# A change to a kernel

A Trainium2 kernel in raw Bass. Each change is traced through the code before it is run; then its result is given, and at the end why.

## The inputs

From the reference program:

~~~python
kernel_name = 'mk_xattn_ffn_d2_seqx_r8_7a8386'
~~~

The reference program's inputs, by name, type and shape:

~~~text
x: float32 [8, 128, 128]
ctx_768: float32 [8, 128, 96]
L0_xattn_Wq: float32 [128, 512]
L0_xattn_Wk: float32 [96, 512]
L0_xattn_Wv: float32 [96, 512]
L0_xattn_Wo: float32 [512, 128]
L0_xattn_bo: float32 [128]
L0_ffn_Wg: float32 [128, 8]
L0_ffn_W1: float32 [8, 128, 256]
L0_ffn_W2: float32 [8, 128, 256]
L0_ffn_W3: float32 [8, 256, 128]
L1_xattn_Wq: float32 [128, 128]
L1_xattn_bq: float32 [128]
L1_xattn_Wk: float32 [96, 128]
L1_xattn_bk: float32 [128]
L1_xattn_Wv: float32 [96, 128]
L1_xattn_bv: float32 [128]
L1_xattn_Wo: float32 [128, 128]
L1_xattn_bo: float32 [128]
L1_ffn_k0: bool [256, 512]
L1_ffn_k1: bool [512, 512]
L1_ffn_k2: bool [512, 128]
L1_ffn_s0: float32 []
L1_ffn_s1: float32 []
L1_ffn_s2: float32 []
~~~

## The kernel

This version passes the check below. Parts that the changes do not touch are left out, as marked.

~~~python
from contextlib import ExitStack
import concourse.bass as bass
from concourse import mybir
F32 = mybir.dt.float32
F32R = mybir.dt.float32r
I32 = mybir.dt.int32
U32 = mybir.dt.uint32
U8 = mybir.dt.uint8
ALU = mybir.AluOpType
ACT = mybir.ActivationFunctionType
X = mybir.AxisListType.X
P = 128
NB = 8
NP = NB // 2
TG = 512
NT = NB * P // TG
C = 128
CK = 96
CK1 = CK + 1
H0, D0 = 8, 64
I0 = H0 * D0
NC0 = I0 // P
E = 8
HID = 256
NH = HID // P
H1, D1 = 16, 8
NG = 4
NS = 4
VW = 32
F1, F2 = 512, 512
EPS = 1e-5
RSQRT_SEED = 0x5F3759DF
def f32(ap):
    return ap.bitcast(F32)
def program(nc, a, out):
    with ExitStack() as ctx:
        def sb(name, shape, dt=F32):
            return ctx.enter_context(nc.sbuf_tensor(name, shape, dt))
        def sem(name):
            return ctx.enter_context(nc.semaphore(name))
        x_sb = sb("x_sb", [P, NB, C])
        ctx_sb = sb("ctx_sb", [P, NB, CK])
# ... lines 43 to 46 left out
        ctxT = sb("ctxT", [CK1, NB * P])
        ctxT_hi = sb("ctxT_hi", [CK1, NB * P], F32R)
        ctxT_lo = sb("ctxT_lo", [CK1, NB * P], F32R)
# ... lines 50 to 60 left out
        wq0, wk0, w12 = w_raw[:, 0, :], w_raw[0:CK, 1, :], w_raw
        wq0_hi = sb("wq0_hi", [C, I0], F32R)
        wq0_lo = sb("wq0_lo", [C, I0], F32R)
        wk0_hi = sb("wk0_hi", [CK1, I0], F32R)
        wk0_lo = sb("wk0_lo", [CK1, I0], F32R)
        wv0 = sb("wv0", [CK, I0])
        wo0 = sb("wo0", [P, NC0, C])
        bo0 = sb("bo0", [P, C])
        kT0 = sb("kT0", [P, NC0, NB * P])
        v0 = sb("v0", [P, NB, I0])
        qo = sb("qo", [P, 2, 2, 2 * I0])
        q_z = qo[:, 0].rearrange("p a (k n) -> p a k n", k=NC0)
        q0 = q_z[:, 0]
# ... lines 74 to 116 left out
        h_a = sb("h_a", [P, 2, NG, TG], F32R)
# ... lines 118 to 134 left out
        lgT = kT0[0:E, 3, :]
        v1 = v0[:, :, 0:C]
        v_a = qo[:, :, :, :].rearrange("p z a (b h d) -> p (z a b) h d", h=H1, d=VW)
        q_all = h_c[:, :, :, :].rearrange("p s k n -> p (s k n)").rearrange("p (g n) -> p g n", g=NG)
        top_w = probs[:, :, :, :].rearrange("p s h k -> p s (h k)")[:, :, 0:TG].rearrange("p s (g m) -> p s g m", g=NG)
        q_sh = h_a[:, 0, 0:2, :]
        p1T = probsT[:, :, :, :].rearrange("p a (r g) q -> p a r g q", r=2)
        h_b = k_st[:, :, :].rearrange("p (s g) (u n) -> p s (g u) n", s=2, u=2)
        D_ORDER = ([(0, 0, m) for m in range(4)] + [(1, 0, 0), (1, 0, 1), (1, 0, 2), (0, 1, 0), (0, 1, 1), (0, 1, 2),
# ... lines 144 to 147 left out
        ps = ctx.enter_context(nc.psum_tensor("ps", [P, 8, 512], F32))
        D_POOL = (0, 2, 8)
        D_BANK = (1, 0, 2, 3, 4, 5)
        ND = len(D_BANK)
        def lo_count(n):
            return sum((m in D_POOL) == (n in D_POOL) for m in range(n + 1))
        M0 = 6
        NK1 = 2 * NP
        LN_BANK = ((M0, 5), (4, M0 + 1), (3, M0 + 1), (0, M0 + 1))
        S_BANK, E_BANK, W_BANK = 0, 2, 4
        def q_bank(n):
            return n if n < NG else 5 + 2 * (n % 2)
        def t_bank(b):
            return 5 if b < NB - 1 else M0
        def o_cols(b):
            return (W_BANK, 0) if b < NB - 1 else (M0, P)
        ld_x, ld_ctx, ld_v0, ld_w0, ld_w1, ld_d = (sem(n) for n in ("ld_x", "ld_ctx", "ld_v0", "ld_w0", "ld_w1", "ld_d"))
        ld_up = [sem("ld_up0"), sem("ld_up1")]
        ld_down = [sem("ld_down0"), sem("ld_down1")]
        stored = sem("stored")
        const_ok, zeros_ok, split_w0, split_w1, masks = (sem(n) for n in (
            "const_ok", "zeros_ok", "split_w0", "split_w1", "masks"))
        pool_step = sem("pool_step")
        ctxT_ps, ctxT_f, ctxT_h, ctxT_ok = (sem(n) for n in ("ctxT_ps", "ctxT_f", "ctxT_h", "ctxT_ok"))
        k0_ps, k0_ok_a, k0_ok_v, v0_ps, v0_ok = (sem(n) for n in ("k0_ps", "k0_ok_a", "k0_ok_v", "v0_ps", "v0_ok"))
        ln_st, ln_mv, ln_nw, ln_seed, ln_rs, ln_nm, ln_xn, ln_ps, ln_hi, ln_lo = (sem(n) for n in (
            "ln_st", "ln_mv", "ln_nw", "ln_seed", "ln_rs", "ln_nm", "ln_xn", "ln_ps", "ln_hi", "ln_lo"))
        xb0, xb1 = sem("xb0"), sem("xb1")
        a_q_ps, a_qe, a_qo, a_s, a_max, a_exp, a_pt_ps, a_pt_v, a_pt_a, a_o, a_rs, a_norm, a_oT, a_wo, a_x = (
            sem("a_" + n) for n in ("q_ps", "qe", "qo", "s", "max", "exp", "pt_ps", "pt_v", "pt_a", "o", "rs", "norm",
                                    "oT", "wo", "x"))
# ... lines 179 to 189 left out
        A = a
        def stacked(ap):
            return ap[:, :].rearrange("c (h p d) -> c h p d", p=NS, d=D1)
        def repeated(ap):
            return ap[:, :].rearrange("c (h d) -> c h d", d=D1).unsqueeze(2).to_broadcast([ap.shape[0], H1, NS, D1])
        def row(ap, n):
            return ap.rearrange("(o c) -> o c", o=1).to_broadcast([n, ap.shape[0]])
        block = ctx.enter_context(nc.Block())
        @block.sync
        def _(sp):
            sp.dma_start(ctx_sb[:, :, :], A["ctx_768"].rearrange("b t c -> t b c")).then_inc(ld_ctx, 16)
            sp.dma_start(wv0[:, :], A["L0_xattn_Wv"]).then_inc(ld_v0, 16)
            sp.dma_start(x_sb[:, :, :], A["x"].rearrange("b t c -> t b c")).then_inc(ld_x, 16)
            for dst, src in ((wk0, A["L0_xattn_Wk"]), (wq0, A["L0_xattn_Wq"]),
                             (wo0[:, :, :], A["L0_xattn_Wo"].rearrange("(k p) c -> p k c", p=P)),
                             (bo0[:, :], row(A["L0_xattn_bo"], P)), (wg[:, :], A["L0_ffn_Wg"])):
                sp.dma_start(dst, src).then_inc(ld_w0, 16)
            for dst, src in ((wq1[:, :], A["L1_xattn_Wq"]), (wk1[0:CK, :], A["L1_xattn_Wk"]),
                             (wk1[CK:CK1, :], row(A["L1_xattn_bk"], 1)), (wv1[0:CK, :], A["L1_xattn_Wv"]),
                             (wv1[CK:CK1, :], row(A["L1_xattn_bv"], 1)), (bq1[:, :], row(A["L1_xattn_bq"], 2)),
                             (wo1[:, :], A["L1_xattn_Wo"]), (bo1[:, :], row(A["L1_xattn_bo"], P))):
                sp.dma_start(dst, src).then_inc(ld_w1, 16)
            for dst, src in ((k0_i[:, :, :], A["L1_ffn_k0"].rearrange("(k p) c -> p k c", p=P)),
                             (k1_i[:, :, :], A["L1_ffn_k1"].rearrange("(k p) c -> p k c", p=P)),
                             (k2_i[:, :, :], A["L1_ffn_k2"].rearrange("(k p) c -> p k c", p=P)),
                             (scale[:, 0:1], row(A["L1_ffn_s0"], P)), (scale[:, 1:2], row(A["L1_ffn_s1"], P)),
                             (scale[:, 2:3], row(A["L1_ffn_s2"], P))):
                sp.dma_start(dst, src).then_inc(ld_d, 16)
            def load_up(e, buf):
                sp.dma_start(w12[:, buf, 0:HID], A["L0_ffn_W1"][bass.ds(e, 1)].rearrange("o p h -> p (o h)")).then_inc(ld_up[buf], 16)
                sp.dma_start(w12[:, buf, HID:2 * HID], A["L0_ffn_W2"][bass.ds(e, 1)].rearrange("o p h -> p (o h)")).then_inc(ld_up[buf], 16)
            def load_down(e, buf):
                sp.dma_start(w3[:, buf, :, :], A["L0_ffn_W3"][bass.ds(e, 1)].rearrange("o (k p) c -> p (o k) c", p=P)).then_inc(ld_down[buf], 16)
            sp.wait_ge(split_w0, 2)
            for buf in range(2):
                load_up(buf, buf)
                load_down(buf, buf)
            with sp.Fori(1, E // 2) as i:
                for buf in range(2):
                    sp.wait_ge(b_lo, i * 2 + (buf - 1))
                    load_up(i * 2 + buf, buf)
                    sp.wait_ge(b_y, i * 4 + (2 * buf - 2))
                    load_down(i * 2 + buf, buf)
            for t in range(NT):
                sp.wait_ge(d_x, t + 1)
                sp.dma_start(out[t * 4:t * 4 + 4].rearrange("b t c -> t b c"),
                             fin[:, t, :].rearrange("p (b c) -> p b c", c=C)).then_inc(stored, 16)
            sp.wait_ge(stored, 16 * NT)
        @block.gpsimd
        def _(pool):
            step = [0]
            def chain(ins):
                step[0] += 1
                ins.then_inc(pool_step, 1)
                pool.wait_ge(pool_step, step[0])
            def ln_root(s, t):
                pool.wait_ge(ln_seed, s)
                bs = slice(4 * t, 4 * t + 4)
                v, y, h, z = ve[:, bs], rs[:, bs], nt[:, bs], nu[:, bs]
                chain(pool.tensor_tensor(h, y, y, ALU.mult))
                chain(pool.tensor_tensor(h, h, v, ALU.mult))
                chain(pool.tensor_scalar(z, h, -10.0 / 3, None, ALU.add))
                chain(pool.tensor_tensor(z, z, h, ALU.mult))
                chain(pool.tensor_scalar(z, z, 5.0, None, ALU.add))
                chain(pool.tensor_tensor(y, z, y, ALU.mult))
                chain(pool.tensor_tensor(h, y, y, ALU.mult))
                chain(pool.tensor_tensor(h, h, v, ALU.mult))
                chain(pool.tensor_scalar(h, h, -0.5 * 0.375 ** 3, 1.5 * 0.375, ALU.mult, ALU.add))
                pool.tensor_tensor(y, h, y, ALU.mult).then_inc(ln_rs, 1)
            def ln_scale(s, t):
                pool.wait_ge(ln_rs, s)
                for b in range(4 * t, 4 * t + 4):
                    pool.tensor_scalar(xn[:, b, :], x_sb[:, b, :], meanvar[:, b, 0:1], rs[:, b:b + 1],
                                       ALU.subtract, ALU.mult).then_inc(ln_xn, 1)
            pool.memset(f32(ones[:, :]), 1.0).then_inc(const_ok, 1)
            chain(pool.memset(ident[:, :], 0.0))
            chain(pool.memset(zero[:, :], 0.0))
            pool.affine_select(out=ident[:, :], in_=ident[:, :], compare_op=ALU.not_equal, fill=1.0, base=0,
                               pattern=[[-1, P]], channel_multiplier=1).then_inc(const_ok, 1)
            pool.wait_ge(const_ok, 2)
            pool.memset(ctxT[CK:CK1, :], 1.0).then_inc(const_ok, 1)
            pool.wait_ge(const_ok, 3)
            chain(pool.iota(iota_e[:, :, :], [[0, NB], [1, E]], base=0, channel_multiplier=0,
                            allow_small_or_imprecise_dtypes=True))
            pool.iota(row_i[:, :], [[0, 1]], base=0, channel_multiplier=1).then_inc(const_ok, 1)
            pool.wait_ge(ld_w0, 16 * 5)
            for w, hi, lo in ((wk0, wk0_hi, wk0_lo), (wq0, wq0_hi, wq0_lo)):
                rows = w.shape[0]
                chain(pool.tensor_copy(hi[0:rows, :], w))
                pool.tensor_tensor(lo[0:rows, :], w, f32(hi[0:rows, :]), ALU.subtract).then_inc(split_w0, 1)
            pool.wait_ge(ld_x, 16)
            for b in range(NB):
                pool.wait_ge(ln_xn, b + 1)
                pool.tensor_tensor(x_sb[:, b, :], x_sb[:, b, :], bo0[:, :], ALU.add).then_inc(xb0, 1)
            pool.wait_ge(ld_w1, 16 * 8)
            def split_repeated(w, hi, lo):
                chain(pool.tensor_copy(stacked(hi), repeated(w)))
                chain(pool.tensor_tensor(stacked(lo), repeated(w), stacked(f32(hi)), ALU.subtract))
                chain(pool.memset(stacked(f32(hi))[:, :, NS - 1, :], 0.0))
                pool.memset(stacked(f32(lo))[:, :, NS - 1, :], 0.0).then_inc(split_w1, 1)
            pool.wait_ge(k0_ps, NC0 * NT)
            split_repeated(wk1, wk1_hi, wk1_lo)
            pool.wait_ge(split_w1, 1)
# ... lines 293 to 295 left out
            def split_expert(e, buf):
# ... lines 297 to 301 left out
                pool.wait_ge(b_hi, e + 1)
                pool.tensor_tensor(w12_lo[:, buf, :], w12[:, buf, :], f32(w12_hi[:, buf, :]), ALU.subtract).then_inc(b_lo, 1)
            split_expert(0, 0)
            split_expert(1, 1)
            pool.wait_ge(ld_d, 16 * 6)
            pool.tensor_scalar(d1_w[:, :, :], k1_u[:, :, :], 2.0, -1.0, ALU.mult, ALU.add).then_inc(d_w, 1)
            pool.tensor_scalar(d2_w[:, :, :], k2_u[:, :, :], 2.0, -1.0, ALU.mult, ALU.add).then_inc(d_w, 1)
            pool.wait_ge(a_q_ps, 2 * NP)
            split_repeated(wq1, wq1_hi, wq1_lo)
            ln_root(1, 0)
# ... lines 312 to 317 left out
            chain(pool.memset(v_a[:, :, :, D1:D1 + 1], 1.0))
            pool.wait_ge(v1_ok, NT)
            pool.tensor_copy(v_a[:, :, :, 0:D1], v1.rearrange("p b (h d) -> p b h d", d=D1)).then_inc(c_v, 1)
            for b in range(NB):
                if b == 4:
                    ln_root(2, 1)
                    pool.wait_ge(ln_rs, 2)
                    chain(pool.tensor_tensor(nm[:, 4:NB], meanvar[:, 4:NB, 0], rs[:, 4:NB], ALU.mult))
                    pool.tensor_scalar(nm[:, 4:NB], nm[:, 4:NB], -1.0, None, ALU.mult).then_inc(ln_nm, 1)
                pool.wait_ge(ln_xn, 2 * NB + b + 1)
                pool.tensor_tensor(x_sb[:, b, :], x_sb[:, b, :], bo1[:, :], ALU.add).then_inc(xb1, 1)
            ln_root(3, 0)
            ln_scale(3, 0)
            for n in D_POOL:
# ... lines 332 to 334 left out
                h = h_at[layer, t]
                pool.tensor_tensor(h[:, 1, m, :], relu[:, n % ND, :], f32(h[:, 0, m, :]), ALU.subtract).then_inc(d_lo_p, 1)
        @block.tensor
        def _(pe):
            def keep_clock(n, bank):
                for _ in range(2 * n):
                    pe.matmul(ps[:, bank, 0:P], ones[:, 0:1].to_broadcast([P, P]), ones[:, :], start=True, stop=True)
            def split3(dst, w_hi, w_lo, x_hi, x_lo, start=True, stop=True):
                pe.matmul(dst, w_hi, x_hi, start=start, stop=False)
                pe.matmul(dst, w_hi, x_lo, start=False, stop=False)
                return pe.matmul(dst, w_lo, x_hi, start=False, stop=stop)
            def ln_transposes(s, t):
                for k in range(4):
                    pe.wait_ge(ln_xn, NB * s + 4 * t + k + 1)
                    ins = pe.transpose(ps[:, LN_BANK[s][t], k * P:(k + 1) * P], xn[:, 4 * t + k, :], ident[:, :])
                ins.then_inc(ln_ps, 1)
            pe.wait_ge(const_ok, 1)
            keep_clock(8, 7)
            pe.wait_ge(const_ok, 2)
            pe.wait_ge(ld_ctx, 16)
            for b in range(NB):
                ins = pe.transpose(ps[0:CK, b // 4, (b % 4) * P:(b % 4 + 1) * P], ctx_sb[:, b, :], ident[:, :])
                if b % 4 == 3:
                    ins.then_inc(ctxT_ps, 1)
            pe.wait_ge(ld_v0, 16)
            for b in range(NB):
                pe.wait_ge(ctxT_f, b // 4 + 1)
                if b >= 2:
                    pe.wait_ge(v0_ok, b - 1)
                pe.matmul(ps[:, 4 + b % 2, :], ctxT[0:CK, b * P:(b + 1) * P], wv0[:, :],
                          start=True, stop=True).then_inc(v0_ps, 1)
            def k0_keys(t, k, bank):
                sl = slice(t * TG, (t + 1) * TG)
                split3(ps[:, bank, :], wk0_hi[0:CK, k * P:(k + 1) * P], wk0_lo[0:CK, k * P:(k + 1) * P],
                       ctxT_hi[0:CK, sl], ctxT_lo[0:CK, sl]).then_inc(k0_ps, 1)
            pe.wait_ge(split_w0, 1)
            pe.wait_ge(ctxT_ok, 1)
            for k in range(NC0):
                k0_keys(0, k, k)
                if k == 0:
                    ln_transposes(0, 0)
                if k == 2:
                    pe.wait_ge(v0_ok, NB)
                    ln_transposes(0, 1)
            pe.wait_ge(split_w0, 2)
            def a_queries(p):
                for m in range(2):
                    for k in (2 * m, 2 * m + 1):
                        ins = split3(ps[:, M0 + m, (k % 2) * 2 * P:(k % 2 + 1) * 2 * P],
                                     wq0_hi[:, k * P:(k + 1) * P], wq0_lo[:, k * P:(k + 1) * P],
                                     xT_hi[:, bass.ds(p * 2 * P, 2 * P)], xT_lo[:, bass.ds(p * 2 * P, 2 * P)])
                    ins.then_inc(a_q_ps, 1)
            def a_scores(p, j):
                for h in range(H0):
                    if j == 0 and h % 4 == 0:
                        pe.wait_ge(a_qe if h == 0 else a_qo, p + 1)
                    rows, k = slice(h % 2 * D0, (h % 2 + 1) * D0), h // 2
                    b = p * 2 + j
                    ins = pe.matmul(ps[:, 2 * j + h % 2, k * P:(k + 1) * P], q0[rows, k, j * P:(j + 1) * P],
                                    kT0[rows, k, b * P:(b + 1) * P], start=True, stop=True)
                ins.then_inc(a_s, 1)
            def a_probs_turn(p, j):
                pe.wait_ge(a_norm, p * 2 + j + 1)
                if j == 1:
                    pe.wait_ge(a_pt_a, p * 3 + 2)
                elif isinstance(p, int) and p == 0:
                    pe.wait_ge(k0_ok_v, 3)
                    pe.wait_ge(k0_ok_a, 3)
                for h in range(H0):
                    ins = pe.transpose(ps[:, 4 + h // 4, (h % 4) * P:(h % 4 + 1) * P], probs[:, j, h, :], ident[:, :])
                ins.then_inc(a_pt_ps, 1)
            def a_values(p, j):
                for h in range(H0):
                    if j == 1 and h == 0:
                        pe.wait_ge(a_pt_v, p + 1)
                    elif h % 4 == 0:
                        pe.wait_ge(a_pt_a, p * 3 + (2 * j + h // 4 + 1 - j))
                    rows = slice(h % 2 * D0, (h % 2 + 1) * D0)
                    ins = pe.matmul(ps[rows, M0 + j, (h // 2) * P:(h // 2 + 1) * P], v0[:, p * 2 + j, h * D0:(h + 1) * D0],
                                    probsT[:, j, h, :], start=True, stop=True)
                ins.then_inc(a_o, 1)
            def a_out(p, j, last):
                bank = (M0 if last else 4) + j
                pe.wait_ge(a_oT, p * 2 + j + 1)
                for k in range(NC0):
                    ins = pe.matmul(ps[:, bank, 0:C], oT[:, j, k * P:(k + 1) * P], wo0[:, k, :],
                                    start=(k == 0), stop=(k == NC0 - 1))
                ins.then_inc(a_wo, 1)
            def a_step(p, first, last):
                if not last:
                    if first:
                        pe.wait_ge(k0_ok_v, 5)
                    a_queries(p + 1)
                    if not first:
                        pe.wait_ge(a_x, p * 2)
                    a_probs_turn(p, 0)
                    a_scores(p + 1, 0)
                else:
                    pe.wait_ge(a_x, p * 2)
                    a_probs_turn(p, 0)
                    for t in range(NT):
                        for b in range(4):
                            bs = (4 * t + b) * P
                            ins = pe.matmul(ps[:, t, b * C:(b + 1) * C], ctxT[:, bs:bs + P], wv1[:, :],
                                            start=True, stop=True)
                        ins.then_inc(v1_ps, 1)
                a_probs_turn(p, 1)
                a_values(p, 0)
                if not last:
                    a_scores(p + 1, 1)
                a_values(p, 1)
                if last:
                    ln_transposes(1, 0)
                a_out(p, 0, last)
                a_out(p, 1, last)
            pe.wait_ge(ln_lo, 1)
            pe.wait_ge(ln_hi, 1)
            a_queries(0)
            pe.wait_ge(ctxT_ok, NT)
            k0_keys(1, 0, 4)
            pe.wait_ge(k0_ok_a, 2)
            pe.wait_ge(k0_ok_v, 2)
            a_scores(0, 0)
            pe.wait_ge(ln_lo, NT)
            pe.wait_ge(ln_hi, NT)
            k0_keys(1, 1, 5)
            a_scores(0, 1)
            k0_keys(1, 2, M0)
            k0_keys(1, 3, M0 + 1)
            a_step(0, True, False)
            for p in range(1, NP - 1):
                a_step(p, False, False)
            a_step(NP - 1, False, True)
# ... lines 468 to 474 left out
            def gate_logits(t):
                split3(ps[0:E, 5 - t, :], wg_hi[:, :], wg_lo[:, :],
                       xT_hi[:, t * TG:(t + 1) * TG], xT_lo[:, t * TG:(t + 1) * TG]).then_inc(g_T, 1)
            def b_hidden(q, buf, t, chunks=range(NH)):
                for c in chunks:
# ... lines 480 to 483 left out
                    for half, bank, s in ((0, c, b_h), (HID, 2 + c, b_g)):
                        w = slice(half + c * P, half + (c + 1) * P)
                        split3(ps[:, bank, :], w12_hi[:, buf, w], w12_lo[:, buf, w],
                               xT_hi[:, sl], xT_lo[:, sl]).then_inc(s, 1)
            def b_down(q, slot, buf, i):
                pe.wait_ge(ld_down[buf], i * 16 + 16)
# ... lines 490 to 704 left out
        def _(act):
            def table(function):
                act.activation(warm[:, :], zero[:, :], function)
            def ln_hi_copy(s, t):
                act.wait_ge(ln_ps, NT * s + t + 1)
                sl = slice(t * TG, (t + 1) * TG)
                act.activation(xT_hi[:, sl], ps[:, LN_BANK[s][t], :], ACT.Copy).then_inc(ln_hi, 1)
            for t in range(NT):
                act.wait_ge(ctxT_ps, t + 1)
                act.activation(ctxT[0:CK, t * TG:(t + 1) * TG], ps[0:CK, t, :], ACT.Copy).then_inc(ctxT_f, 1)
            act.wait_ge(const_ok, 3)
            act.wait_ge(ctxT_f, NT)
            for b in range(NB):
                act.wait_ge(v0_ps, b + 1)
                act.activation(v0[:, b, :], ps[:, 4 + b % 2, :], ACT.Copy).then_inc(v0_ok, 1)
                if b < NT:
                    sl = slice(b * TG, (b + 1) * TG)
                    act.activation(ctxT_hi[:, sl], ctxT[:, sl], ACT.Copy).then_inc(ctxT_h, 1)
            ln_hi_copy(0, 0)
            for k in (0, 2):
                act.wait_ge(k0_ps, k + 1)
                act.activation(kT0[:, k, 0:TG], ps[:, k, :], ACT.Copy).then_inc(k0_ok_a, 1)
            ln_hi_copy(0, 1)
            def a_query_copy(n):
                act.wait_ge(a_q_ps, n + 2)
                act.activation(q0[:, 2:4, :], ps[:, M0 + 1, :].rearrange("p (k t) -> p k t", k=2), ACT.Copy,
                               scale=D0 ** -0.5).then_inc(a_qo, 1)
            def a_exp_heads(p, j):
                act.wait_ge(a_max, p * 2 + j + 1)
                for h in range(H0):
                    ins = act.activation(probs[:, j, h, :], ps[:, 2 * j + h % 2, (h // 2) * P:(h // 2 + 1) * P], ACT.Exp,
                                         bias=negmax[:, j, h:h + 1], scale=1.0, accum_out=sums[:, j, h:h + 1])
                ins.then_inc(a_exp, 1)
            def a_oT_copy(p, j):
                act.wait_ge(a_o, p * 2 + j + 1)
                act.activation(oT[:, j, :], ps[:, M0 + j, :], ACT.Copy).then_inc(a_oT, 1)
            def a_probsT_copy(p, j):
                act.wait_ge(a_pt_ps, p * 2 + j + 1)
                for m in range(j, 2):
                    act.activation(probsT[:, j, 4 * m:4 * m + 4, :].rearrange("p h k -> p (h k)"), ps[:, 4 + m, :],
                                   ACT.Copy).then_inc(a_pt_a, 1)
            def a_step(p, last):
                if not last:
                    a_query_copy(p * 2 + 2)
                a_probsT_copy(p, 0)
                a_probsT_copy(p, 1)
                if not last:
                    a_exp_heads(p + 1, 0)
                a_oT_copy(p, 0)
                a_oT_copy(p, 1)
                if last:
                    for k in range(NT):
                        act.wait_ge(v1_ps, k + 1)
                        act.activation(v1[:, 4 * k:4 * k + 4, :], ps[:, k, :].rearrange("p (b c) -> p b c", c=C),
                                       ACT.Copy).then_inc(v1_ok, 1)
                    ln_hi_copy(1, 0)
                else:
                    a_exp_heads(p + 1, 1)
            a_query_copy(0)
            act.wait_ge(k0_ps, NC0 + 1)
            act.activation(kT0[:, 0, TG:2 * TG], ps[:, 4, :], ACT.Copy).then_inc(k0_ok_a, 1)
            a_exp_heads(0, 0)
            a_exp_heads(0, 1)
            with act.Fori(0, NP - 1) as p:
                a_step(p, False)
            a_step(NP - 1, True)
            table(ACT.Silu)
            def b_silu_step(q):
                for c in range(NH):
                    v = q * NH + c
                    act.wait_ge(b_h, v + 1)
                    if not (isinstance(q, int) and q == 0):
                        act.wait_ge(b_u, v - 1)
                    act.activation(silu[:, c, :], ps[:, c, :], ACT.Silu).then_inc(b_silu, 1)
            def k1_signed(i, m):
                act.wait_ge(k1_ps, i * 2 + (m + 1))
                act.activation(part[:, m, :], ps[:, M0 + m, :], ACT.Copy, scale=sign[:, 1:2]).then_inc(k1_part, 1)
            def gate_copy(t):
                act.wait_ge(g_T, t + 1)
                act.activation(lgT[:, t * TG:(t + 1) * TG], ps[0:E, 5 - t, :], ACT.Copy).then_inc(g_lT, 1)
            b_silu_step(0)
            ln_hi_copy(1, 1)
# ... lines 787 to 816 left out
            def c_exp_half(b, a):
                act.wait_ge(c_st, 2 * b + a + 1)
                act.activation(p1T[:, a, :, :, :].rearrange("p r g q -> p r (g q)"), ps[:, E_BANK:E_BANK + 2, :], ACT.Exp,
                               scale=D1 ** -0.5).then_inc(c_exp, 1)
# ... lines 821 to 877 left out
        def _(dve):
            nwt = [0]
            def ln_stats(b):
                dve.bn_stats(stats[:, b:b + 1, :].rearrange("p o s -> p (o s)") if isinstance(b, int) else
                             stats[:, bass.ds(b, 1), :].rearrange("p o s -> p (o s)"),
                             x_sb[:, b, :] if isinstance(b, int) else
                             x_sb[:, bass.ds(b, 1), :].rearrange("p o c -> p (o c)")).then_inc(ln_st, 1)
            def newton(ins):
                nwt[0] += 1
                ins.then_inc(ln_nw, 1)
                dve.wait_ge(ln_nw, nwt[0])
# ... lines 889 to 892 left out
            def ln_guess(s, t):
# ... lines 894 to 899 left out
                return ins
            def ln_seed_pool(s, t):
                ln_guess(s, t).then_inc(ln_seed, 1)
            def ln_root(s, t):
                bs = slice(4 * t, 4 * t + 4)
                newton(ln_guess(s, t))
                newton(dve.tensor_tensor(nt[:, bs], rs[:, bs], rs[:, bs], ALU.mult))
                newton(dve.tensor_tensor(nu[:, bs], nt[:, bs], ve[:, bs], ALU.mult))
                newton(dve.scalar_tensor_tensor(nt[:, bs], nu[:, bs], -10.0 / 3, nu[:, bs], ALU.add, ALU.mult))
                newton(dve.scalar_tensor_tensor(rs[:, bs], nt[:, bs], 5.0, rs[:, bs], ALU.add, ALU.mult))
                newton(dve.tensor_tensor(nt[:, bs], rs[:, bs], rs[:, bs], ALU.mult))
                newton(dve.scalar_tensor_tensor(nu[:, bs], nt[:, bs], -0.5 * 0.375 ** 3, ve[:, bs], ALU.mult, ALU.mult))
                newton(dve.scalar_tensor_tensor(rs[:, bs], nu[:, bs], 1.5 * 0.375, rs[:, bs], ALU.add, ALU.mult))
            def ln_scale(t):
                for b in range(4 * t, 4 * t + 4):
                    dve.tensor_scalar(xn[:, b, :], x_sb[:, b, :], meanvar[:, b, 0:1], rs[:, b:b + 1],
                                      ALU.subtract, ALU.mult).then_inc(ln_xn, 1)
            def ln_low(s, t):
                dve.wait_ge(ln_hi, NT * s + t + 1)
                sl = slice(t * TG, (t + 1) * TG)
                dve.tensor_tensor(xT_lo[:, sl], ps[:, LN_BANK[s][t], :], f32(xT_hi[:, sl]), ALU.subtract).then_inc(ln_lo, 1)
            dve.wait_ge(ld_x, 16)
            for b in range(NB):
                ln_stats(b)
            ln_root(0, 0)
            ln_scale(0)
            for t in range(NT):
                dve.wait_ge(ctxT_h, t + 1)
                sl = slice(t * TG, (t + 1) * TG)
                dve.tensor_tensor(ctxT_lo[:, sl], ctxT[:, sl], f32(ctxT_hi[:, sl]), ALU.subtract).then_inc(ctxT_ok, 1)
            ln_root(0, 1)
            ln_scale(1)
            def k0_copy(t, k, bank):
                dve.wait_ge(k0_ps, NC0 * t + k + 1)
                dve.tensor_copy(kT0[:, k, t * TG:(t + 1) * TG], ps[:, bank, :]).then_inc(k0_ok_v, 1)
            ln_low(0, 0)
            k0_copy(0, 1, 1)
            k0_copy(0, 3, 3)
            def small_weights():
                dve.wait_ge(ld_d, 16 * 6)
                dve.tensor_tensor(d0_w[:, :], k0_u[:, 0, :], k0_u[:, 1, :], ALU.subtract).then_inc(d_w, 1)
                dve.tensor_scalar(scale2[:, :], scale[:, :], 2.0, None, ALU.mult).then_inc(masks, 1)
                dve.wait_ge(masks, 1)
                dve.tensor_scalar(scale2[:, 0:1], scale2[:, 0:1], 2.0, None, ALU.mult).then_inc(masks, 1)
                dve.wait_ge(ld_w0, 16 * 5)
                dve.tensor_copy(wg_hi[:, :], wg[:, :]).then_inc(masks, 1)
                dve.wait_ge(masks, 3)
                dve.tensor_tensor(wg_lo[:, :], wg[:, :], f32(wg_hi[:, :]), ALU.subtract).then_inc(masks, 1)
            def stack_masks():
                dve.wait_ge(const_ok, 4)
                dve.tensor_scalar(bit_i[:, 0:1], row_i[:, :], 4, 1, ALU.logical_shift_right, ALU.bitwise_and).then_inc(masks, 1)
                dve.tensor_scalar(bit_i[:, 1:2], row_i[:, :], 3, 3, ALU.logical_shift_right, ALU.bitwise_and).then_inc(masks, 1)
# ... lines 952 to 958 left out
                dve.wait_ge(masks, 10)
                dve.wait_ge(ld_w1, 16 * 8)
                dve.tensor_scalar(bq1_r[:, :], bq1[:, :], sign[0:2, 2:3], None, ALU.mult).then_inc(masks, 1)
                dve.wait_ge(masks, 11)
# ... lines 963 to 966 left out
            def a_query_copy(n):
                dve.wait_ge(a_q_ps, n + 1)
                dve.tensor_scalar(q0[:, 0:2, :], ps[:, M0, :].rearrange("p (k t) -> p k t", k=2), D0 ** -0.5, None,
                                  ALU.mult).then_inc(a_qe, 1)
            def a_rowmax(p, j):
                dve.wait_ge(a_s, p * 2 + j + 1)
                dve.tensor_reduce(negmax[:, j, :].rearrange("p (h a) -> p a h", a=2),
                                  ps[:, 2 * j:2 * j + 2, :].rearrange("p a (h k) -> p a h k", k=P),
                                  X, ALU.max, negate=True).then_inc(a_max, 1)
            def a_probsT_copy(p):
                dve.wait_ge(a_pt_ps, p * 2 + 2)
                dve.tensor_copy(probsT[:, 1, 0:4, :].rearrange("p h k -> p (h k)"), ps[:, 4, :]).then_inc(a_pt_v, 1)
            def a_normalise(p, j):
                dve.wait_ge(a_exp, p * 2 + j + 1)
                dve.reciprocal(rsum[:, j, :], sums[:, j, :]).then_inc(a_rs, 1)
                dve.wait_ge(a_rs, p * 2 + j + 1)
                dve.tensor_tensor(probs[:, j, :, :], probs[:, j, :, :],
                                  rsum[:, j, :].unsqueeze(2).to_broadcast([P, H0, P]), ALU.mult).then_inc(a_norm, 1)
            def a_residual(p, j, last):
                dve.wait_ge(a_wo, p * 2 + j + 1)
                xs = x_sb[:, bass.ds(p * 2 + j, 1), :].rearrange("p o c -> p (o c)")
                dve.tensor_tensor(xs, ps[:, (M0 if last else 4) + j, 0:C], xs, ALU.add).then_inc(a_x, 1)
            def a_step(p, first, last):
                if not last:
                    a_query_copy(p * 2 + 2)
                if last:
                    ln_seed_pool(1, 0)
                a_normalise(p, 1)
                if not last:
                    a_rowmax(p + 1, 0)
                    a_probsT_copy(p)
                if not first:
                    for j in range(2):
                        dve.wait_ge(a_x, p * 2 + (j - 1))
                        ln_stats(p * 2 + (j - 2))
                if last:
                    a_probsT_copy(p)
                    dve.wait_ge(ln_rs, 1)
                    ln_scale(0)
                else:
                    a_rowmax(p + 1, 1)
                    a_normalise(p + 1, 0)
                a_residual(p, 0, last)
                if last:
                    ln_low(1, 0)
                a_residual(p, 1, last)
            a_query_copy(0)
            ln_low(0, 1)
            small_weights()
            a_rowmax(0, 0)
            k0_copy(1, 1, 5)
            a_rowmax(0, 1)
            k0_copy(1, 2, M0)
            k0_copy(1, 3, M0 + 1)
            a_normalise(0, 0)
            dve.wait_ge(xb0, NB)
            a_step(0, True, False)
            with dve.Fori(1, NP - 1) as p:
                a_step(p, False, False)
# ... lines 1026 to 1211 left out
_INS = ['x', 'ctx_768', 'L0_xattn_Wq', 'L0_xattn_Wk', 'L0_xattn_Wv', 'L0_xattn_Wo', 'L0_xattn_bo', 'L0_ffn_Wg',
# ... lines 1213 to 1215 left out
def kernel(**inputs):
# ... lines 1217 to 1222 left out
    for name in _INS:
# ... lines 1224 to 1228 left out
        args[name] = nc.dram_tensor(f"in_{name}", v.shape, _mybir.dt.from_np(v.dtype), kind="ExternalInput").ap()
    shape = inputs['x'].shape
    out = nc.dram_tensor("out_0", shape, _mybir.dt.float32, kind="ExternalOutput").ap()
# ... lines 1232 to 1235 left out
~~~

## The check

Each version is built for the chip and then run in the instruction-level simulator with its race detector on. The run must end, and the outputs must be finite and agree with the reference within bounds. A version can fail by a data race, a semaphore race, a deadlock, NaN or inf, wrong values, a read of memory that it has not written, or a refusal by the build. The simulator fills memory that was never written with NaN and refuses most reads of bytes that still belong to an earlier tile. The race detector takes semaphore waits and drains, with what follows from them, as order. Queue order serves between TensorE's matmuls and transposes, except in the row-tile case below; on another engine it does not order a compute instruction's write after an earlier compute instruction's read, whatever the distance. It also counts as data races, when nothing orders them, two engines on one PSUM bank and 32-partition quadrant, reads included; two matmuls from different row tiles of one tiling mode into one bank and quadrant; and two Pool instructions in which different Q7 cores both read or both write the same 16 partitions, the cores being counted from each operand's start partition. A wait on an engine's compute instruction covers its earlier compute instructions. Most reads of SBUF or PSUM bytes last written under another tensor's name are refused, padding included.

## Change 1, to the kernel above

~~~diff
--- before.py
+++ after.py
@@ -135,6 +135,7 @@
         lgT = kT0[0:E, 3, :]
         v1 = v0[:, :, 0:C]
         v_a = qo[:, :, :, :].rearrange("p z a (b h d) -> p (z a b) h d", h=H1, d=VW)
+        wv0_hi, wv0_lo = h_a[0:CK, 0, 2, :], h_a[0:CK, 0, 3, :]
         q_all = h_c[:, :, :, :].rearrange("p s k n -> p (s k n)").rearrange("p (g n) -> p g n", g=NG)
         top_w = probs[:, :, :, :].rearrange("p s h k -> p s (h k)")[:, :, 0:TG].rearrange("p s (g m) -> p s g m", g=NG)
         q_sh = h_a[:, 0, 0:2, :]
@@ -153,7 +154,7 @@
             return sum((m in D_POOL) == (n in D_POOL) for m in range(n + 1))
         M0 = 6
         NK1 = 2 * NP
-        LN_BANK = ((M0, 5), (4, M0 + 1), (3, M0 + 1), (0, M0 + 1))
+        LN_BANK = ((M0, M0), (4, M0 + 1), (3, M0 + 1), (0, M0 + 1))
         S_BANK, E_BANK, W_BANK = 0, 2, 4
         def q_bank(n):
             return n if n < NG else 5 + 2 * (n % 2)
@@ -161,7 +162,8 @@
             return 5 if b < NB - 1 else M0
         def o_cols(b):
             return (W_BANK, 0) if b < NB - 1 else (M0, P)
-        ld_x, ld_ctx, ld_v0, ld_w0, ld_w1, ld_d = (sem(n) for n in ("ld_x", "ld_ctx", "ld_v0", "ld_w0", "ld_w1", "ld_d"))
+        ld_x, ld_ctx, ld_k0, ld_v0, ld_q0, ld_w0, ld_w1, ld_d = (
+            sem("ld_" + n) for n in ("x", "ctx", "k0", "v0", "q0", "w0", "w1", "d"))
         ld_up = [sem("ld_up0"), sem("ld_up1")]
         ld_down = [sem("ld_down0"), sem("ld_down1")]
         stored = sem("stored")
@@ -169,7 +171,8 @@
             "const_ok", "zeros_ok", "split_w0", "split_w1", "masks"))
         pool_step = sem("pool_step")
         ctxT_ps, ctxT_f, ctxT_h, ctxT_ok = (sem(n) for n in ("ctxT_ps", "ctxT_f", "ctxT_h", "ctxT_ok"))
-        k0_ps, k0_ok_a, k0_ok_v, v0_ps, v0_ok = (sem(n) for n in ("k0_ps", "k0_ok_a", "k0_ok_v", "v0_ps", "v0_ok"))
+        k0_ps, k0_ok_a, k0_ok_v, v0_ps, v0_ok_a, v0_ok_v = (
+            sem(n) for n in ("k0_ps", "k0_ok_a", "k0_ok_v", "v0_ps", "v0_ok_a", "v0_ok_v"))
         ln_st, ln_mv, ln_nw, ln_seed, ln_rs, ln_nm, ln_xn, ln_ps, ln_hi, ln_lo = (sem(n) for n in (
             "ln_st", "ln_mv", "ln_nw", "ln_seed", "ln_rs", "ln_nm", "ln_xn", "ln_ps", "ln_hi", "ln_lo"))
         xb0, xb1 = sem("xb0"), sem("xb1")
@@ -197,11 +200,16 @@
         block = ctx.enter_context(nc.Block())
         @block.sync
         def _(sp):
-            sp.dma_start(ctx_sb[:, :, :], A["ctx_768"].rearrange("b t c -> t b c")).then_inc(ld_ctx, 16)
+            def load_half(dst, src, t, done):
+                sp.dma_start(dst[:, 4 * t:4 * t + 4, :], src[4 * t:4 * t + 4].rearrange("b t c -> t b c")).then_inc(done, 16)
+            sp.dma_start(wk0, A["L0_xattn_Wk"]).then_inc(ld_k0, 16)
+            for t in range(NT):
+                load_half(ctx_sb, A["ctx_768"], t, ld_ctx)
             sp.dma_start(wv0[:, :], A["L0_xattn_Wv"]).then_inc(ld_v0, 16)
-            sp.dma_start(x_sb[:, :, :], A["x"].rearrange("b t c -> t b c")).then_inc(ld_x, 16)
-            for dst, src in ((wk0, A["L0_xattn_Wk"]), (wq0, A["L0_xattn_Wq"]),
-                             (wo0[:, :, :], A["L0_xattn_Wo"].rearrange("(k p) c -> p k c", p=P)),
+            load_half(x_sb, A["x"], 0, ld_x)
+            sp.dma_start(wq0, A["L0_xattn_Wq"]).then_inc(ld_q0, 16)
+            load_half(x_sb, A["x"], 1, ld_x)
+            for dst, src in ((wo0[:, :, :], A["L0_xattn_Wo"].rearrange("(k p) c -> p k c", p=P)),
                              (bo0[:, :], row(A["L0_xattn_bo"], P)), (wg[:, :], A["L0_ffn_Wg"])):
                 sp.dma_start(dst, src).then_inc(ld_w0, 16)
             for dst, src in ((wq1[:, :], A["L1_xattn_Wq"]), (wk1[0:CK, :], A["L1_xattn_Wk"]),
@@ -220,7 +228,7 @@
                 sp.dma_start(w12[:, buf, HID:2 * HID], A["L0_ffn_W2"][bass.ds(e, 1)].rearrange("o p h -> p (o h)")).then_inc(ld_up[buf], 16)
             def load_down(e, buf):
                 sp.dma_start(w3[:, buf, :, :], A["L0_ffn_W3"][bass.ds(e, 1)].rearrange("o (k p) c -> p (o k) c", p=P)).then_inc(ld_down[buf], 16)
-            sp.wait_ge(split_w0, 2)
+            sp.wait_ge(split_w0, 3)
             for buf in range(2):
                 load_up(buf, buf)
                 load_down(buf, buf)
@@ -243,7 +251,7 @@
                 ins.then_inc(pool_step, 1)
                 pool.wait_ge(pool_step, step[0])
             def ln_root(s, t):
-                pool.wait_ge(ln_seed, s)
+                pool.wait_ge(ln_seed, s + 1)
                 bs = slice(4 * t, 4 * t + 4)
                 v, y, h, z = ve[:, bs], rs[:, bs], nt[:, bs], nu[:, bs]
                 chain(pool.tensor_tensor(h, y, y, ALU.mult))
@@ -257,7 +265,7 @@
                 chain(pool.tensor_scalar(h, h, -0.5 * 0.375 ** 3, 1.5 * 0.375, ALU.mult, ALU.add))
                 pool.tensor_tensor(y, h, y, ALU.mult).then_inc(ln_rs, 1)
             def ln_scale(s, t):
-                pool.wait_ge(ln_rs, s)
+                pool.wait_ge(ln_rs, s + 1)
                 for b in range(4 * t, 4 * t + 4):
                     pool.tensor_scalar(xn[:, b, :], x_sb[:, b, :], meanvar[:, b, 0:1], rs[:, b:b + 1],
                                        ALU.subtract, ALU.mult).then_inc(ln_xn, 1)
@@ -267,17 +275,22 @@
             pool.affine_select(out=ident[:, :], in_=ident[:, :], compare_op=ALU.not_equal, fill=1.0, base=0,
                                pattern=[[-1, P]], channel_multiplier=1).then_inc(const_ok, 1)
             pool.wait_ge(const_ok, 2)
-            pool.memset(ctxT[CK:CK1, :], 1.0).then_inc(const_ok, 1)
-            pool.wait_ge(const_ok, 3)
             chain(pool.iota(iota_e[:, :, :], [[0, NB], [1, E]], base=0, channel_multiplier=0,
                             allow_small_or_imprecise_dtypes=True))
             pool.iota(row_i[:, :], [[0, 1]], base=0, channel_multiplier=1).then_inc(const_ok, 1)
-            pool.wait_ge(ld_w0, 16 * 5)
-            for w, hi, lo in ((wk0, wk0_hi, wk0_lo), (wq0, wq0_hi, wq0_lo)):
-                rows = w.shape[0]
-                chain(pool.tensor_copy(hi[0:rows, :], w))
-                pool.tensor_tensor(lo[0:rows, :], w, f32(hi[0:rows, :]), ALU.subtract).then_inc(split_w0, 1)
-            pool.wait_ge(ld_x, 16)
+            for loaded, w, hi, lo in ((ld_k0, wk0, wk0_hi[0:CK, :], wk0_lo[0:CK, :]), (ld_v0, wv0[:, :], wv0_hi, wv0_lo),
+                                      (ld_q0, wq0, wq0_hi[:, :], wq0_lo[:, :])):
+                pool.wait_ge(loaded, 16)
+                chain(pool.tensor_copy(hi, w))
+                pool.tensor_tensor(lo, w, f32(hi), ALU.subtract).then_inc(split_w0, 1)
+            pool.wait_ge(split_w0, 3)
+            chain(pool.memset(ctxT[CK:CK1, :], 1.0))
+            chain(pool.memset(f32(ctxT_hi[CK:CK1, :]), 1.0))
+            pool.memset(f32(ctxT_lo[CK:CK1, :]), 0.0).then_inc(const_ok, 1)
+            pool.wait_ge(ld_x, 16 * NT)
+            ln_root(0, 1)
+            ln_scale(0, 1)
+            pool.wait_ge(ld_w0, 16 * 3)
             for b in range(NB):
                 pool.wait_ge(ln_xn, b + 1)
                 pool.tensor_tensor(x_sb[:, b, :], x_sb[:, b, :], bo0[:, :], ALU.add).then_inc(xb0, 1)
@@ -321,7 +334,7 @@
             for b in range(NB):
                 if b == 4:
                     ln_root(2, 1)
-                    pool.wait_ge(ln_rs, 2)
+                    pool.wait_ge(ln_rs, 3)
                     chain(pool.tensor_tensor(nm[:, 4:NB], meanvar[:, 4:NB, 0], rs[:, 4:NB], ALU.mult))
                     pool.tensor_scalar(nm[:, 4:NB], nm[:, 4:NB], -1.0, None, ALU.mult).then_inc(ln_nm, 1)
                 pool.wait_ge(ln_xn, 2 * NB + b + 1)
@@ -351,32 +364,36 @@
             pe.wait_ge(const_ok, 1)
             keep_clock(8, 7)
             pe.wait_ge(const_ok, 2)
-            pe.wait_ge(ld_ctx, 16)
             for b in range(NB):
+                if b % 4 == 0:
+                    pe.wait_ge(ld_ctx, 16 * (b // 4 + 1))
                 ins = pe.transpose(ps[0:CK, b // 4, (b % 4) * P:(b % 4 + 1) * P], ctx_sb[:, b, :], ident[:, :])
                 if b % 4 == 3:
                     ins.then_inc(ctxT_ps, 1)
-            pe.wait_ge(ld_v0, 16)
-            for b in range(NB):
-                pe.wait_ge(ctxT_f, b // 4 + 1)
-                if b >= 2:
-                    pe.wait_ge(v0_ok, b - 1)
-                pe.matmul(ps[:, 4 + b % 2, :], ctxT[0:CK, b * P:(b + 1) * P], wv0[:, :],
-                          start=True, stop=True).then_inc(v0_ps, 1)
+            keep_clock(2, 7)
             def k0_keys(t, k, bank):
                 sl = slice(t * TG, (t + 1) * TG)
                 split3(ps[:, bank, :], wk0_hi[0:CK, k * P:(k + 1) * P], wk0_lo[0:CK, k * P:(k + 1) * P],
                        ctxT_hi[0:CK, sl], ctxT_lo[0:CK, sl]).then_inc(k0_ps, 1)
+            def v0_values(b):
+                sl = slice(b * P, (b + 1) * P)
+                if b >= 2:
+                    pe.wait_ge(v0_ok_a, b - 1)
+                split3(ps[:, 4 + b % 2, :], ctxT_hi[0:CK, sl], ctxT_lo[0:CK, sl], wv0_hi, wv0_lo).then_inc(v0_ps, 1)
             pe.wait_ge(split_w0, 1)
             pe.wait_ge(ctxT_ok, 1)
-            for k in range(NC0):
-                k0_keys(0, k, k)
-                if k == 0:
-                    ln_transposes(0, 0)
-                if k == 2:
-                    pe.wait_ge(v0_ok, NB)
-                    ln_transposes(0, 1)
+            k0_keys(0, 0, 2)
+            k0_keys(0, 1, 3)
+            pe.wait_ge(ctxT_ok, NT)
+            pe.wait_ge(ctxT_f, NT)
+            k0_keys(0, 2, 0)
+            k0_keys(0, 3, 1)
             pe.wait_ge(split_w0, 2)
+            for b in range(4):
+                v0_values(b)
+            ln_transposes(0, 0)
+            v0_values(4)
+            v0_values(5)
             def a_queries(p):
                 for m in range(2):
                     for k in (2 * m, 2 * m + 1):
@@ -398,7 +415,7 @@
                 if j == 1:
                     pe.wait_ge(a_pt_a, p * 3 + 2)
                 elif isinstance(p, int) and p == 0:
-                    pe.wait_ge(k0_ok_v, 3)
+                    pe.wait_ge(k0_ok_v, 5)
                     pe.wait_ge(k0_ok_a, 3)
                 for h in range(H0):
                     ins = pe.transpose(ps[:, 4 + h // 4, (h % 4) * P:(h % 4 + 1) * P], probs[:, j, h, :], ident[:, :])
@@ -423,7 +440,7 @@
             def a_step(p, first, last):
                 if not last:
                     if first:
-                        pe.wait_ge(k0_ok_v, 5)
+                        pe.wait_ge(k0_ok_v, 4)
                     a_queries(p + 1)
                     if not first:
                         pe.wait_ge(a_x, p * 2)
@@ -432,6 +449,7 @@
                 else:
                     pe.wait_ge(a_x, p * 2)
                     a_probs_turn(p, 0)
+                    pe.wait_ge(const_ok, 4)
                     for t in range(NT):
                         for b in range(4):
                             bs = (4 * t + b) * P
@@ -445,23 +463,31 @@
                 a_values(p, 1)
                 if last:
                     ln_transposes(1, 0)
+                if first:
+                    pe.wait_ge(a_oT, 1)
+                    ln_transposes(0, 1)
+                    pe.wait_ge(ld_w0, 16 * 3)
                 a_out(p, 0, last)
                 a_out(p, 1, last)
+            pe.wait_ge(split_w0, 3)
             pe.wait_ge(ln_lo, 1)
             pe.wait_ge(ln_hi, 1)
             a_queries(0)
-            pe.wait_ge(ctxT_ok, NT)
-            k0_keys(1, 0, 4)
+            v0_values(6)
             pe.wait_ge(k0_ok_a, 2)
             pe.wait_ge(k0_ok_v, 2)
             a_scores(0, 0)
+            a_scores(0, 1)
+            v0_values(7)
+            k0_keys(1, 0, M0)
+            k0_keys(1, 1, M0 + 1)
+            pe.wait_ge(v0_ok_a, NB - 1)
+            k0_keys(1, 2, 4)
+            pe.wait_ge(v0_ok_v, 1)
+            k0_keys(1, 3, 5)
+            a_step(0, True, False)
             pe.wait_ge(ln_lo, NT)
             pe.wait_ge(ln_hi, NT)
-            k0_keys(1, 1, 5)
-            a_scores(0, 1)
-            k0_keys(1, 2, M0)
-            k0_keys(1, 3, M0 + 1)
-            a_step(0, True, False)
             for p in range(1, NP - 1):
                 a_step(p, False, False)
             a_step(NP - 1, False, True)
@@ -711,20 +737,22 @@
                 act.activation(xT_hi[:, sl], ps[:, LN_BANK[s][t], :], ACT.Copy).then_inc(ln_hi, 1)
             for t in range(NT):
                 act.wait_ge(ctxT_ps, t + 1)
+                act.activation(ctxT_hi[0:CK, t * TG:(t + 1) * TG], ps[0:CK, t, :], ACT.Copy).then_inc(ctxT_h, 1)
+            for t in range(NT):
                 act.activation(ctxT[0:CK, t * TG:(t + 1) * TG], ps[0:CK, t, :], ACT.Copy).then_inc(ctxT_f, 1)
-            act.wait_ge(const_ok, 3)
-            act.wait_ge(ctxT_f, NT)
-            for b in range(NB):
+            def k0_copy(t, k, bank):
+                act.wait_ge(k0_ps, NC0 * t + k + 1)
+                act.activation(kT0[:, k, t * TG:(t + 1) * TG], ps[:, bank, :], ACT.Copy).then_inc(k0_ok_a, 1)
+            def v0_copy(b):
                 act.wait_ge(v0_ps, b + 1)
-                act.activation(v0[:, b, :], ps[:, 4 + b % 2, :], ACT.Copy).then_inc(v0_ok, 1)
-                if b < NT:
-                    sl = slice(b * TG, (b + 1) * TG)
-                    act.activation(ctxT_hi[:, sl], ctxT[:, sl], ACT.Copy).then_inc(ctxT_h, 1)
+                act.activation(v0[:, b, :], ps[:, 4 + b % 2, :], ACT.Copy).then_inc(v0_ok_a, 1)
+            k0_copy(0, 0, 2)
+            k0_copy(0, 2, 0)
+            for b in range(4):
+                v0_copy(b)
             ln_hi_copy(0, 0)
-            for k in (0, 2):
-                act.wait_ge(k0_ps, k + 1)
-                act.activation(kT0[:, k, 0:TG], ps[:, k, :], ACT.Copy).then_inc(k0_ok_a, 1)
-            ln_hi_copy(0, 1)
+            v0_copy(4)
+            v0_copy(5)
             def a_query_copy(n):
                 act.wait_ge(a_q_ps, n + 2)
                 act.activation(q0[:, 2:4, :], ps[:, M0 + 1, :].rearrange("p (k t) -> p k t", k=2), ACT.Copy,
@@ -743,7 +771,7 @@
                 for m in range(j, 2):
                     act.activation(probsT[:, j, 4 * m:4 * m + 4, :].rearrange("p h k -> p (h k)"), ps[:, 4 + m, :],
                                    ACT.Copy).then_inc(a_pt_a, 1)
-            def a_step(p, last):
+            def a_step(p, first, last):
                 if not last:
                     a_query_copy(p * 2 + 2)
                 a_probsT_copy(p, 0)
@@ -752,6 +780,8 @@
                     a_exp_heads(p + 1, 0)
                 a_oT_copy(p, 0)
                 a_oT_copy(p, 1)
+                if first:
+                    ln_hi_copy(0, 1)
                 if last:
                     for k in range(NT):
                         act.wait_ge(v1_ps, k + 1)
@@ -761,13 +791,14 @@
                 else:
                     a_exp_heads(p + 1, 1)
             a_query_copy(0)
-            act.wait_ge(k0_ps, NC0 + 1)
-            act.activation(kT0[:, 0, TG:2 * TG], ps[:, 4, :], ACT.Copy).then_inc(k0_ok_a, 1)
+            v0_copy(6)
             a_exp_heads(0, 0)
+            k0_copy(1, 2, 4)
             a_exp_heads(0, 1)
-            with act.Fori(0, NP - 1) as p:
-                a_step(p, False)
-            a_step(NP - 1, True)
+            a_step(0, True, False)
+            with act.Fori(1, NP - 1) as p:
+                a_step(p, False, False)
+            a_step(NP - 1, False, True)
             table(ACT.Silu)
             def b_silu_step(q):
                 for c in range(NH):
@@ -918,30 +949,31 @@
                 dve.wait_ge(ln_hi, NT * s + t + 1)
                 sl = slice(t * TG, (t + 1) * TG)
                 dve.tensor_tensor(xT_lo[:, sl], ps[:, LN_BANK[s][t], :], f32(xT_hi[:, sl]), ALU.subtract).then_inc(ln_lo, 1)
+            for t in range(NT):
+                dve.wait_ge(ctxT_h, t + 1)
+                sl = slice(t * TG, (t + 1) * TG)
+                dve.tensor_tensor(ctxT_lo[0:CK, sl], ps[0:CK, t, :], f32(ctxT_hi[0:CK, sl]), ALU.subtract).then_inc(ctxT_ok, 1)
             dve.wait_ge(ld_x, 16)
-            for b in range(NB):
+            for b in range(4):
                 ln_stats(b)
             ln_root(0, 0)
             ln_scale(0)
-            for t in range(NT):
-                dve.wait_ge(ctxT_h, t + 1)
-                sl = slice(t * TG, (t + 1) * TG)
-                dve.tensor_tensor(ctxT_lo[:, sl], ctxT[:, sl], f32(ctxT_hi[:, sl]), ALU.subtract).then_inc(ctxT_ok, 1)
-            ln_root(0, 1)
-            ln_scale(1)
             def k0_copy(t, k, bank):
                 dve.wait_ge(k0_ps, NC0 * t + k + 1)
                 dve.tensor_copy(kT0[:, k, t * TG:(t + 1) * TG], ps[:, bank, :]).then_inc(k0_ok_v, 1)
+            k0_copy(0, 1, 3)
+            dve.wait_ge(ld_x, 16 * NT)
+            for b in range(4, NB):
+                ln_stats(b)
             ln_low(0, 0)
-            k0_copy(0, 1, 1)
-            k0_copy(0, 3, 3)
+            k0_copy(0, 3, 1)
             def small_weights():
                 dve.wait_ge(ld_d, 16 * 6)
                 dve.tensor_tensor(d0_w[:, :], k0_u[:, 0, :], k0_u[:, 1, :], ALU.subtract).then_inc(d_w, 1)
                 dve.tensor_scalar(scale2[:, :], scale[:, :], 2.0, None, ALU.mult).then_inc(masks, 1)
                 dve.wait_ge(masks, 1)
                 dve.tensor_scalar(scale2[:, 0:1], scale2[:, 0:1], 2.0, None, ALU.mult).then_inc(masks, 1)
-                dve.wait_ge(ld_w0, 16 * 5)
+                dve.wait_ge(ld_w0, 16 * 3)
                 dve.tensor_copy(wg_hi[:, :], wg[:, :]).then_inc(masks, 1)
                 dve.wait_ge(masks, 3)
                 dve.tensor_tensor(wg_lo[:, :], wg[:, :], f32(wg_hi[:, :]), ALU.subtract).then_inc(masks, 1)
@@ -991,6 +1023,7 @@
                     a_query_copy(p * 2 + 2)
                 if last:
                     ln_seed_pool(1, 0)
+                    small_weights()
                 a_normalise(p, 1)
                 if not last:
                     a_rowmax(p + 1, 0)
@@ -1001,25 +1034,28 @@
                         ln_stats(p * 2 + (j - 2))
                 if last:
                     a_probsT_copy(p)
-                    dve.wait_ge(ln_rs, 1)
+                    dve.wait_ge(ln_rs, 2)
                     ln_scale(0)
                 else:
                     a_rowmax(p + 1, 1)
                     a_normalise(p + 1, 0)
+                if first:
+                    ln_low(0, 1)
+                    dve.wait_ge(xb0, NB)
                 a_residual(p, 0, last)
                 if last:
                     ln_low(1, 0)
                 a_residual(p, 1, last)
             a_query_copy(0)
-            ln_low(0, 1)
-            small_weights()
+            ln_seed_pool(0, 1)
             a_rowmax(0, 0)
-            k0_copy(1, 1, 5)
             a_rowmax(0, 1)
-            k0_copy(1, 2, M0)
-            k0_copy(1, 3, M0 + 1)
+            dve.wait_ge(v0_ps, NB)
+            dve.tensor_copy(v0[:, NB - 1, :], ps[:, 5, :]).then_inc(v0_ok_v, 1)
+            k0_copy(1, 0, M0)
+            k0_copy(1, 1, M0 + 1)
+            k0_copy(1, 3, 5)
             a_normalise(0, 0)
-            dve.wait_ge(xb0, NB)
             a_step(0, True, False)
             with dve.Fori(1, NP - 1) as p:
                 a_step(p, False, False)
~~~

### Trace

1. The hunks in order.
- `wv0_hi, wv0_lo` become views of `h_a` slots (0,2) and (0,3), 96 rows, F32R.
- `LN_BANK[0]` moves from (6, 5) to (6, 6).
- Semaphores `ld_k0`, `ld_q0`, `v0_ok_a` and `v0_ok_v` appear. `ld_x` and `ld_ctx` now total 32, and `ld_w0` totals 48.
- sync: `ctx_sb` and `x_sb` load in halves, weights are reordered, and the `split_w0` wait becomes 3.
- gpsimd: `ln_root`/`ln_scale` waits become s+1. Three weight splits run, then memsets of row 96 of `ctxT`, `ctxT_hi` and `ctxT_lo`, then `ln_root(0, 1)` and `ln_scale(0, 1)`.
- tensor: v0 becomes a split product. Key chunks go to banks 2, 3, 0, 1, then 6, 7, 4, 5. `ln_transposes(0, 1)` moves into the first step.
- scalar: `ctxT_hi` is copied straight from PSUM banks 0 and 1, then `ctxT` from the same banks. The `const_ok` and `ctxT_f` waits go, and step 0 is peeled.
- vector: `ctxT_lo` is now subtracted from `ps[0:CK, t, :]`. The statistics are halved, v0 chunk 7 is copied here, and `small_weights` moves to the last step.

2. Load counts. `ld_x` gets 16 per half. DVE's `dve.wait_ge(ld_x, 16)` could in principle be met by mixed increments of two in-flight DMAs: the Trainium skill's DMA page warns that two DMAs sharing a semaphore can pass an intermediate count before the first has landed. The same question arises for PE's `ld_ctx` at 16, which guards the transposes of `ctx_sb[:, 0:4]` while both halves are in flight. In this program's SP queue both halves are issued with no wait between. Whether the simulator models the split increments is not settled by the code, so this remains a possible semaphore race, not a certain one.

3. Semaphore totals. `split_w0` takes 1 (wk0), 2 (wv0), 3 (wq0). PE waits 1 before keys, 2 before values and 3 before queries, so all match. `const_ok` is 1 ones, 2 ident, 3 `row_i`, 4 after the `ctxT_lo` memset. `stack_masks` still waits 4, which covers `row_i`. PE's read of the full `ctxT` for v1 waits `const_ok` 4, which closes row 96.

4. LayerNorm counts. `ln_seed_pool(0, 1)` makes seed 1 and (1,0) makes 2. Pool waits s+1, that is 1 and 2. `ln_rs` is 1 and then 2, matching DVE's new `dve.wait_ge(ln_rs, 2)`. `ln_xn` 1–4 comes from DVE `ln_scale(0)` and 5–8 from Pool. A cycle? Pool `ln_root(0, 1)` needs DVE past `a_query_copy(0)`, which needs `a_queries(0)`, which needs `split_w0` 3 and `ln_lo` 1. None of these needs `ln_root(0, 1)`. No cycle. `ln_moments` and `ln_guess` are partly left out.

5. Are `wv0_hi` and `wv0_lo` written first under that name? Pool writes both within `h_a` and increments `split_w0` to 2; `v0_values` follows `pe.wait_ge(split_w0, 2)`. `q_sh` uses slots 0 and 1 only. Closed for the prologue.

6. Now banks 0 and 1 in the prologue. PE transposes `ctx_sb` into `ps[0:CK, 0]` and `ps[0:CK, 1]`, raising `ctxT_ps` to 1 and then 2. ACT after the change:
- waits `ctxT_ps` 1, reads bank 0 into `ctxT_hi`, `ctxT_h` = 1
- waits `ctxT_ps` 2, reads bank 1, `ctxT_h` = 2
- reads bank 0 again into `ctxT[0:CK, 0:512]`, `ctxT_f` = 1
- reads bank 1 again, `ctxT_f` = 2.

DVE:
- `dve.wait_ge(ctxT_h, t + 1)` with t = 0, then `dve.tensor_tensor(ctxT_lo[0:CK, sl], ps[0:CK, t, :], ...)` reads bank 0
- waits `ctxT_h` 2 and reads bank 1.

Does anything order DVE's read of bank 0 against ACT's second read of bank 0? `ctxT_h` orders DVE after ACT's first read only. The second ACT loop, `for t in range(NT): act.activation(ctxT[0:CK, ...], ps[0:CK, t, :], ...)`, has no wait of its own: neither `ctxT_ok` nor anything DVE raises. DVE in turn does not wait on `ctxT_f`. So these two accesses are unordered, on bank 0, partitions 0–95, quadrants 0 to 2. For t = 1 the same holds: DVE after `ctxT_h` 2, ACT's fourth activation free. The Trainium skill's PSUM page says that ScalarE and VectorE reads of one bank and quadrant collide, reads against reads included. The check counts that as a data race.

7. Could a later wait repair it? ACT's next wait is `act.wait_ge(k0_ps, 1)`, after both activations have been issued. PE's `pe.wait_ge(ctxT_ok, NT)` and `pe.wait_ge(ctxT_f, NT)` order PE's overwrite of banks 0 and 1 after both readers, but not the readers against each other. Before the change DVE subtracted from SBUF `ctxT`, so ACT alone read the transposes of `ctx_sb` in these banks. The conflict follows from the new operand.

8. Remaining places. Values: chunk 6 waits `v0_ok_a` 5 (bank 4 free), chunk 7 waits 6 (bank 5 free). `k0_keys(1, 2, 4)` waits `v0_ok_a` 7, and `k0_keys(1, 3, 5)` waits `v0_ok_v` 1. Keys in 6 and 7 follow `a_scores(0, 0)`, which waited for `a_qe` and `a_qo` 1. `k0_ok_v` counts (0,1), (0,3), (1,0), (1,1), (1,3) as 1–5; `a_queries(1)` waits 4, freeing 6 and 7, and the turn waits 5 with `k0_ok_a` 3, freeing 5 and 4. These close.

9. First-step transposes into bank 6: `a_oT` 1 covers ACT's read of it. ACT's `ln_hi_copy(0, 1)` then precedes DVE's `ln_low(0, 1)` through `ln_hi` 2, and the next `a_queries` waits `ln_lo` 2 and `ln_hi` 2. This pair is sequenced on one bank, unlike step 6. `a_residual` waits `xb0` 8, and Pool's adds do not depend on it.

10. Weighing: the ACT and DVE reads of banks 0 and 1 at the very start are unordered on every schedule. The shared-count loads are only a possible fault. No build refusal or cycle was found on the printed lines. The forecast is a data race, a PSUM bank conflict between ScalarE's `ctxT` copy and VectorE's `ctxT_lo` subtraction.

Verdict before the run: it fails with a data race (chance of passing: 4 in 100).

### Result

The version failed with a semaphore race.

~~~text
SemaphoreRace: PE (I-389) waits for semaphore $101 ld_ctx >= 16, which can be met by SP (I-53) (incremented it to 16) and also by SP (I-54) (incremented it to 32): on hardware the wait may pass after either.
~~~

## Why change 1 failed

Another version passed the same check. Against the failing version (the hunks that bear on the fault; one other is left out):

~~~diff
--- before.py
+++ after.py
@@ -162,8 +162,9 @@
             return 5 if b < NB - 1 else M0
         def o_cols(b):
             return (W_BANK, 0) if b < NB - 1 else (M0, P)
-        ld_x, ld_ctx, ld_k0, ld_v0, ld_q0, ld_w0, ld_w1, ld_d = (
-            sem("ld_" + n) for n in ("x", "ctx", "k0", "v0", "q0", "w0", "w1", "d"))
+        ld_k0, ld_v0, ld_q0, ld_w0, ld_w1, ld_d = (sem("ld_" + n) for n in ("k0", "v0", "q0", "w0", "w1", "d"))
+        ld_x = [sem("ld_x0"), sem("ld_x1")]
+        ld_ctx = [sem("ld_ctx0"), sem("ld_ctx1")]
         ld_up = [sem("ld_up0"), sem("ld_up1")]
         ld_down = [sem("ld_down0"), sem("ld_down1")]
         stored = sem("stored")
@@ -201,7 +202,7 @@
         @block.sync
         def _(sp):
             def load_half(dst, src, t, done):
-                sp.dma_start(dst[:, 4 * t:4 * t + 4, :], src[4 * t:4 * t + 4].rearrange("b t c -> t b c")).then_inc(done, 16)
+                sp.dma_start(dst[:, 4 * t:4 * t + 4, :], src[4 * t:4 * t + 4].rearrange("b t c -> t b c")).then_inc(done[t], 16)
             sp.dma_start(wk0, A["L0_xattn_Wk"]).then_inc(ld_k0, 16)
             for t in range(NT):
                 load_half(ctx_sb, A["ctx_768"], t, ld_ctx)
@@ -287,7 +288,8 @@
             chain(pool.memset(ctxT[CK:CK1, :], 1.0))
             chain(pool.memset(f32(ctxT_hi[CK:CK1, :]), 1.0))
             pool.memset(f32(ctxT_lo[CK:CK1, :]), 0.0).then_inc(const_ok, 1)
-            pool.wait_ge(ld_x, 16 * NT)
+            pool.wait_ge(const_ok, 4)
+            pool.wait_ge(ld_x[1], 16)
             ln_root(0, 1)
             ln_scale(0, 1)
             pool.wait_ge(ld_w0, 16 * 3)
@@ -366,7 +368,7 @@
             pe.wait_ge(const_ok, 2)
             for b in range(NB):
                 if b % 4 == 0:
-                    pe.wait_ge(ld_ctx, 16 * (b // 4 + 1))
+                    pe.wait_ge(ld_ctx[b // 4], 16)
                 ins = pe.transpose(ps[0:CK, b // 4, (b % 4) * P:(b % 4 + 1) * P], ctx_sb[:, b, :], ident[:, :])
                 if b % 4 == 3:
                     ins.then_inc(ctxT_ps, 1)
@@ -739,6 +742,7 @@
                 act.wait_ge(ctxT_ps, t + 1)
                 act.activation(ctxT_hi[0:CK, t * TG:(t + 1) * TG], ps[0:CK, t, :], ACT.Copy).then_inc(ctxT_h, 1)
             for t in range(NT):
+                act.wait_ge(ctxT_ok, t + 1)
                 act.activation(ctxT[0:CK, t * TG:(t + 1) * TG], ps[0:CK, t, :], ACT.Copy).then_inc(ctxT_f, 1)
             def k0_copy(t, k, bank):
                 act.wait_ge(k0_ps, NC0 * t + k + 1)
@@ -953,7 +957,7 @@
                 dve.wait_ge(ctxT_h, t + 1)
                 sl = slice(t * TG, (t + 1) * TG)
                 dve.tensor_tensor(ctxT_lo[0:CK, sl], ps[0:CK, t, :], f32(ctxT_hi[0:CK, sl]), ALU.subtract).then_inc(ctxT_ok, 1)
-            dve.wait_ge(ld_x, 16)
+            dve.wait_ge(ld_x[0], 16)
             for b in range(4):
                 ln_stats(b)
             ln_root(0, 0)
@@ -962,7 +966,7 @@
                 dve.wait_ge(k0_ps, NC0 * t + k + 1)
                 dve.tensor_copy(kT0[:, k, t * TG:(t + 1) * TG], ps[:, bank, :]).then_inc(k0_ok_v, 1)
             k0_copy(0, 1, 3)
-            dve.wait_ge(ld_x, 16 * NT)
+            dve.wait_ge(ld_x[1], 16)
             for b in range(4, NB):
                 ln_stats(b)
             ln_low(0, 0)
~~~

The message's wait is PE's `pe.wait_ge(ld_ctx, 16 * (b // 4 + 1))` at b = 0, which asks for 16. Change 1 split the load, and `load_half(ctx_sb, A["ctx_768"], t, ld_ctx)` issues two DMAs with no wait between them, each doing `.then_inc(done, 16)` on `ld_ctx`. SP I-53 takes it to 16 and I-54 to 32; they are the two halves, since no other printed line raises `ld_ctx`. A wait for 16 that either load can meet does not say which half arrived. The rule is the message's own. Totals such as `ld_w0` at 48 after three loads are met only when all have landed. The kernel before the change raised `ld_ctx` by one load, so 16 was its full count.

`ld_ctx = [sem("ld_ctx0"), sem("ld_ctx1")]`, `.then_inc(done[t], 16)` and `pe.wait_ge(ld_ctx[b // 4], 16)` cure it: each semaphore counts one load. `ld_x` had the same form at `dve.wait_ge(ld_x, 16)` and is split too.

A chip could be harmed: the Trainium skill's DMA page says two in-flight DMAs on one semaphore let early completions of the later fill the count, with stale data observed. PE could then transpose part of `ctx_sb` before it lands.

The trace in hindsight. Step 2 reached the right lines, quoted the rule, and then left them as "a possible semaphore race, not a certain one", because it took the simulator's handling of partial increments to be undecided. The verdict did not need that: the check lists a semaphore race as a failure without defining it, and the message names one from whole increments alone, a wait for 16 on a semaphore that two unordered loads take to 32. Step 10 repeated the demotion and ranked the bank conflict above it. It also did not ask which is met first: the `ld_ctx` wait precedes the transposes that raise `ctxT_ps`, on which every access in step 6 depends.

Step 6's conflict between ScalarE's second read and VectorE's read of banks 0 and 1 is sound from the printed code, though no run reported it (not run). The passing version removes it with `act.wait_ge(ctxT_ok, t + 1)`, which puts ScalarE's second read of each bank after VectorE's.

The trace also missed a hazard on Pool. Change 1 leaves no wait on `const_ok` between the memset of `ctxT_lo[CK:CK1, :]`, whose operand starts at partition 96, and `ln_root(0, 1)`, whose operands start at partition 0, so by the check's counting different Q7 cores write partitions 96 to 111 with no printed order between them (not run). The passing version adds `pool.wait_ge(const_ok, 4)` there.

To carry over. When one load is split into several DMAs that are in flight together, check every wait for less than the semaphore's full total; give each part its own semaphore, since an intermediate count does not tell which part has landed.
